# A change to a kernel

A Trainium2 kernel in raw Bass. Each change is traced through the code before it is run; then its result is given, and at the end why.

## The inputs

From the reference program:

~~~python
kernel_name = 'mk_gnn_preln_d1_gnn_r8_2806d4'
_drawn_inputs = setup_inputs
def setup_inputs(seed: int=0):
    np.random.seed(seed)
    _w = jnp.asarray
    def _rec_inputs():
        import jax
        import jax.numpy as jnp
        _gk = jax.random.key(seed)
        x = -0.000202 + 1 * jax.random.normal(jax.random.fold_in(_gk, 1), (12500, 64), jnp.float32)
        src = jax.random.randint(jax.random.fold_in(_gk, 2), (400000,), 0, 12500, jnp.int32)
        dst = jax.random.randint(jax.random.fold_in(_gk, 3), (400000,), 0, 12500, jnp.int32)
        _o = jnp.argsort(dst, stable=True)
        src = src[_o]
        dst = dst[_o]
        return (x, src, dst)
    x, src, dst = _rec_inputs()
    def _L0_gnn_setup():
        import jax, jax.numpy as jnp
        import numpy as np
        N_NODES = 12500
        N_EDGES = 200000
        IN_CH = 64
        OUT_CH = 64
        key = jax.random.key(seed)
        k1, k2, k3, k4 = jax.random.split(key, 4)
        x = jax.random.normal(k1, (N_NODES, IN_CH), dtype=jnp.float32)
        edge_index = jax.random.randint(k2, (2, N_EDGES), 0, N_NODES, dtype=jnp.int64)
        W1 = jax.random.normal(k3, (2 * IN_CH, OUT_CH), dtype=jnp.float32) * (1.0 / np.sqrt(2 * IN_CH))
        b1 = jnp.zeros((OUT_CH,), dtype=jnp.float32)
        W2 = jax.random.normal(k4, (OUT_CH, OUT_CH), dtype=jnp.float32) * (1.0 / np.sqrt(OUT_CH))
        b2 = jnp.zeros((OUT_CH,), dtype=jnp.float32)
        return {'x': x, 'edge_index': edge_index, 'W1': W1, 'b1': b1, 'W2': W2, 'b2': b2}
    _L0_gnn_all = _L0_gnn_setup()
    _L0_gnn_in = {k: v for k, v in _L0_gnn_all.items() if k in ('W1', 'b1', 'W2', 'b2')}
    del _L0_gnn_all
    return {'x': x, 'src': src, 'dst': dst, 'L0_gnn_W1': _L0_gnn_in['W1'], 'L0_gnn_b1': _L0_gnn_in['b1'], 'L0_gnn_W2': _L0_gnn_in['W2'], 'L0_gnn_b2': _L0_gnn_in['b2']}
def setup_inputs(seed=0):
    import zlib
    import numpy as np
    out = dict(_drawn_inputs(seed))
    spreads = {'L0_gnn_b1': (0.0, 0.1), 'L0_gnn_b2': (0.0, 0.1)}
    factors = {}
    for name, (base, spread) in spreads.items():
        noise = np.random.default_rng([zlib.crc32(name.encode()), seed]).standard_normal(out[name].shape)
        drawn = base * np.exp(spread * noise) if base else spread * noise
        out[name] = jnp.asarray(drawn.astype(out[name].dtype))
    for name, factor in factors.items():
        out[name] = (out[name] * factor).astype(out[name].dtype)
    return out
~~~

## The kernel

This version passes the check below. Parts that the changes do not touch are left out, as marked.

~~~python
from contextlib import ExitStack
import concourse.bass as bass
from concourse import mybir
F32 = mybir.dt.float32
BF16 = mybir.dt.bfloat16
FP16 = mybir.dt.float16
I32 = mybir.dt.int32
ALU = mybir.AluOpType
ACT = mybir.ActivationFunctionType
AX_X = mybir.AxisListType.X
FLT_MAX = 3.4028234663852886e38
EPS = 1e-5
P = 128
def edge_conv(nc, x, src, dst, W1, b1, W2, b2, out):
    N, C = x.shape
    E = src.shape[0]
    TILES = E // P
    CHUNK = 12
    RING = 18
    CHUNKS = TILES // CHUNK
    TAIL = TILES - CHUNKS * CHUNK
    assert E == P * TILES and 0 < TAIL <= 8 and TAIL % 2 == 1
    W = CHUNK * C
    GROUP = 8
    GROUPS = (CHUNK + GROUP - 1) // GROUP
    NP = 125
    NJ = N // NP
    SPARE = 96
    SPRAY = 112
    assert NP * NJ == N
    PIECES, PJ = 5, NJ // 5
    BLOCK = 160
    SAMPLES = E // BLOCK
    SCOLS = SAMPLES // NP
    assert SCOLS * NP == SAMPLES
    BLK_RING = 28
    BATCH = 10
    SEARCHES = NJ + 1
    AE_RING = 2
    ZW = 2500
    ZEROS = TILES * C // ZW
    assert ZEROS * ZW == TILES * C
    ZQ = 4
    assert ZEROS % ZQ == 0
    OUT_OF_RANGE = float(1 << 22)
    OCTET = 8
    PAGES = -(-N // (OCTET * P))
    PARTS = 3
    QUARTER = 32
    assert N - (PAGES - 1) * OCTET * P <= OCTET * QUARTER and PARTS * QUARTER <= P
    KEYS_AHEAD, MATCH_AHEAD, PICK_AHEAD, CHOOSE_AHEAD = 5, 4, 3, 2
    FREE = 2
    PRESET_AT = 5
    PREFIX = 14
    FIRST_PICK = PICK_AHEAD
    def picks_in(c):
        return FIRST_PICK <= c < CHUNKS
    def pick_number(c):
        return c - FIRST_PICK
    def picks_below(c):
        return max(0, min(c, CHUNKS) - FIRST_PICK)
    def gathered_tiles(c):
        return (CHUNK - 1 if picks_in(c) else CHUNK) if c < CHUNKS else TAIL
    def gathered_count(c):
        return 16 * sum(gathered_tiles(d) for d in range(c % RING, c + 1, RING))
    BATCHED = 13
    BATCHES = -(-(CHUNKS + 1) // BATCHED)
    SRC_RING = 3
    SPLIT_AHEAD, FLAGS_AHEAD = KEYS_AHEAD + 2, 4
    MARKS = 2 * BATCHED
    assert CHUNKS % BATCHED == 0
    PAGES_FIRST = PAGES // 2 + 1
    with ExitStack() as ctx:
        def sb(name, shape, dt=F32):
            return ctx.enter_context(nc.sbuf_tensor(name, shape, dt))
        def psum(name, shape, dt=F32):
            return ctx.enter_context(nc.psum_tensor(name, shape, dt))
        def sem(name):
            return ctx.enter_context(nc.semaphore(name))
        a_table = nc.dram_tensor("a_table", [N, C], F32).ap()
        b_table = nc.dram_tensor("b_table", [N, C], F32).ap()
        a_edges = nc.dram_tensor("a_edges", [E, C], F32).ap()
        states = nc.dram_tensor("states", [E, C], F32).ap()
        rows = sb("rows", [P, RING, W])
        a_fill = sb("a_fill", [P, AE_RING, W])
        state = sb("state", [P, 2, W])
        zt = sb("zt", [P, GROUPS, 512])
        src_idx = sb("src_idx", [P, SRC_RING, BATCHED, CHUNK], I32)
        same = sb("same", [P, TILES])
        keep = sb("keep", [P, 2, 2, BATCHED * CHUNK])
        dst_all = sb("dst_all", [P, TILES + 1], I32)
        shared = sb("shared", [P, PAGES * PARTS * OCTET * C // 2])
        xs = shared[:, 0:NJ * C].rearrange("p (j c) -> p j c", c=C)
        table = shared[:, :].bitcast(BF16).rearrange("p (g t w) -> p g t w", t=PARTS, w=OCTET * C)
        zero_rows = rows[:, PREFIX:RING, :].rearrange("p s w -> p (s w)")[:, 0:ZW]
        page = a_fill[:, :, :].rearrange("p s w -> p (s w)")[:, 0:2 * OCTET * C].rearrange(
            "p (s w) -> p s w", s=2)
        a_rows = sb("a_rows", [P, NJ, C])
        squares = sb("squares", [P, PJ * C])
        ht = sb("ht", [P, 2, 256])
        blocks = sb("blocks", [P, BLK_RING, BLOCK], I32)
        junk_act = zt[:, :, :].rearrange("p g w -> p (g w)").bitcast(mybir.dt.int8)
        ident = sb("ident", [P, P])
        ones = sb("ones", [P, P])
        w1_raw = sb("w1_raw", [P, 2, C])
        w1_diag = sb("w1_diag", [P, 2, 2, C])
        w2_diag = sb("w2_diag", [P, 2, C])
# ... lines 108 to 158 left out
        ps_m = psum("ps_m", [P, GROUPS, 512])
# ... lines 160 to 168 left out
        zero_row_set = sem("zero_row_set")
# ... lines 170 to 175 left out
        fill_step = sem("fill_step")
        max_step = sem("max_step")
# ... lines 178 to 203 left out
        same_ready = sem("same_ready")
        src_loaded = [sem(f"src_loaded{s}") for s in range(SRC_RING)]
        gathered = [sem(f"gathered{s}") for s in range(RING)]
        a_loaded = [sem(f"a_loaded{s}") for s in range(AE_RING)]
        carry_set = sem("carry_set")
        keep_ready = sem("keep_ready")
        z_ready = sem("z_ready")
        z_turned = sem("z_turned")
        relu_done = sem("relu_done")
        messages = sem("messages")
        state_stored = [sem(f"state_stored{s}") for s in range(2)]
        last_turned = sem("last_turned")
        carry_ready = sem("carry_ready")
# ... lines 217 to 242 left out
        src_lanes = src.rearrange("(p t) -> p t", p=P)
        dst_lanes = dst.rearrange("(p t) -> p t", p=P)
        dst_blocks = dst.rearrange("(b k) -> b k", k=BLOCK)
        a_lanes = a_edges.rearrange("(p t) c -> p (t c)", p=P)
        state_lanes = states.rearrange("(p t) c -> p (t c)", p=P)
        ROW_PARTS = ((0, SPRAY), (SPRAY, NP))
        def at(index, column):
            return bass.IndirectOffsetOnAxis(ap=index[:, column:column + 1], axis=0)
        def pairs(tiles):
            return [(k, min(2, tiles - k)) for k in range(0, tiles, 2)]
        def groups(tiles):
            return [(g, min(GROUP, tiles - g * GROUP)) for g in range((tiles + GROUP - 1) // GROUP)]
        block = ctx.enter_context(nc.Block())
        @block.sync
        def _(sp):
            for a, b in ROW_PARTS:
                sp.dma_start(dst_rows[a:b, :], dst.rearrange("(p k) -> p k", p=NP)[a:b, :]).then_inc(samples_loaded, 16)
            for q in range(PIECES):
                for a, b in ROW_PARTS:
                    sp.dma_start(xs[a:b, q * PJ:(q + 1) * PJ, :],
                                 x_nodes[a:b, q * PJ:(q + 1) * PJ, :]).then_inc(x_loaded[q], 16)
            def load_src(q):
                tiles = min(BATCHED * CHUNK, TILES - q * BATCHED * CHUNK)
                sp.dma_start(src_idx[:, q % SRC_RING, :, :].rearrange("p k t -> p (k t)")[:, 0:tiles],
                             src_lanes[:, q * BATCHED * CHUNK:q * BATCHED * CHUNK + tiles]
                             ).then_inc(src_loaded[q % SRC_RING], 16)
            for q in range(SRC_RING):
                load_src(q)
            sp.dma_start(dst_all[:, 1:], dst_lanes).then_inc(dst_loaded, 16)
            sp.wait_ge(zero_row_set, 1)
            for z in range(ZEROS):
                if z >= ZQ:
                    sp.wait_ge(zeros_stored[z % ZQ], 16 * (z // ZQ))
                sp.dma_start(a_lanes[:, z * ZW:(z + 1) * ZW], zero_rows).then_inc(zeros_stored[z % ZQ], 16)
            for s in range(ZQ):
                sp.wait_ge(zeros_stored[s], 16 * ZEROS // ZQ)
            sp.wait_ge(a_scattered, 16 * NJ)
            sp.wait_ge(page_part, PAGES * PARTS)
            for c in range(CHUNKS + 1):
                if c % BATCHED == 1 and SRC_RING <= c // BATCHED + 2 < BATCHES:
                    q = c // BATCHED + 2
                    over = (q - SRC_RING) * BATCHED + BATCHED - 1
                    sp.wait_ge(gathered[over % RING], gathered_count(over))
                    sp.wait_ge(keys_split, q - SRC_RING + 1)
                    load_src(q)
                tiles = CHUNK if c < CHUNKS else TAIL
                if c >= 1:
                    sp.wait_ge(fill_step, (c - 1) * CHUNK + 1)
                sp.dma_start(a_fill[:, c % AE_RING, 0:tiles * C],
                             a_lanes[:, c * W:c * W + tiles * C]).then_inc(a_loaded[c % AE_RING], 16)
            sp.wait_ge(picked, picks_below(CHUNKS) + FREE)
            sp.wait_ge(head_stored, 16)
            for a, b in ROW_PARTS:
                sp.dma_start(xs[a:b, :, :], x_nodes[a:b, :, :]).then_inc(x_again, 16)
            for g in range(NJ // BATCH):
                sp.wait_ge(out_ready, g + 1)
                for a, b in ROW_PARTS:
                    sp.dma_start(out_nodes[a:b, g * BATCH:(g + 1) * BATCH, :],
                                 a_rows[a:b, g * BATCH:(g + 1) * BATCH, :]).then_inc(out_stored, 16)
            sp.wait_ge(out_stored, 32 * (NJ // BATCH))
        @block.gpsimd
        def _(pool):
            nc.gpsimd.iota(rank_i[:, :], pattern=[[1, P + 1]], base=0, channel_multiplier=0).then_inc(pool_ranks, 1)
            nc.gpsimd.iota(page_i[:, :], pattern=[[P, PAGES]], base=0, channel_multiplier=1).then_inc(pool_ranks, 1)
            nc.gpsimd.iota(nid_i[0:NP, :], pattern=[[1, SEARCHES]], base=0, channel_multiplier=NJ).then_inc(pool_const, 1)
            nc.gpsimd.memset(ones[:, :], 1.0).then_inc(pool_step, 1)
            nc.gpsimd.memset(ident[:, :], 0.0).then_inc(pool_step, 1)
            nc.gpsimd.iota(lane_i[:, 0:1], pattern=[[0, 1]], base=-1, channel_multiplier=TILES).then_inc(pool_const, 1)
# ... lines 311 to 323 left out
            def gather_chunk(c, done=None):
                q, j = divmod(c, BATCHED)
                if j == 0:
                    pool.wait_ge(src_loaded[q % SRC_RING], (q // SRC_RING + 1) * 16)
                for t in range(gathered_tiles(c)):
                    nc.gpsimd.indirect_dma_start(
                        out=rows[:, c % RING, t * C:(t + 1) * C], out_offset=None,
                        in_=b_table, in_offset=at(src_idx[:, q % SRC_RING, j, :], t)).then_inc(done or gathered[c % RING], 16)
            def search(a, b):
                for j in range(a, min(b, SEARCHES)):
                    if j >= BLK_RING:
                        pool.wait_ge(blk_used, j - BLK_RING + 1)
                    nc.gpsimd.indirect_dma_start(
                        out=blocks[:, j % BLK_RING, :], out_offset=None,
                        in_=dst_blocks, in_offset=at(blk_idx, j)).then_inc(blk_loaded[j % BLK_RING], 16)
# ... lines 339 to 346 left out
            def scatter_a(a, b):
                for j in range(a, b):
                    nc.gpsimd.indirect_dma_start(
                        out=a_edges, out_offset=at(first_idx, j), in_=a_rows[:, j, :], in_offset=None,
                        bounds_check=E - 1, oob_is_err=False).then_inc(a_scattered, 16)
# ... lines 352 to 380 left out
        def _(act):
# ... lines 382 to 384 left out
            def count_blocks(until):
                for j in range(counted[0], until):
                    act.wait_ge(blk_loaded[j % BLK_RING], 16 * (j // BLK_RING + 1))
                    if j >= 2:
                        act.wait_ge(blk_used, j - 1)
                    nc.scalar.activation(junk_act[0:NP, j % 2 * BLOCK:(j % 2 + 1) * BLOCK], blocks[0:NP, j % BLK_RING, :],
                                         ACT.Sign, scale=-1.0, bias=nid_half[0:NP, j:j + 1],
                                         accum_out=below[0:NP, j:j + 1]).then_inc(blk_used, 1)
                counted[0] = until
            def square(q):
                act.wait_ge(centred, q + 1)
                if q >= 1:
                    act.wait_ge(var_ready, q)
                nc.scalar.activation(squares[0:NP, :], xs[0:NP, q * PJ:(q + 1) * PJ, :].rearrange("p j c -> p (j c)"),
                                     ACT.Square).then_inc(squared, 1)
            def deviation(q):
                act.wait_ge(var_ready, q + 1)
                nc.scalar.activation(stat[0:NP, q, 3, :], stat[0:NP, q, 2, :], ACT.Sqrt, scale=1.0 / C,
                                     bias=eps[0:NP, :]).then_inc(sd_ready, 1)
# ... lines 404 to 427 left out
            def load_page(g):
                first_row = g * OCTET * P
                full = min(P, (N - first_row) // OCTET)
                part = b_table[first_row:first_row + full * OCTET, :].rearrange("(l e) c -> l (e c)", e=OCTET)
                rest = (N - first_row) % OCTET if full < P else 0
                for top in range(0, PARTS * QUARTER, QUARTER) if g == PAGES - 1 else (0,):
                    act.dma_start(page[top:top + full, g % 2, :], part).then_inc(page_loaded[g % 2], 16)
                    if rest:
                        act.dma_start(page[top + full:top + full + 1, g % 2, 0:rest * C],
                                      b_table[N - rest:N, :].rearrange("(o e) c -> o (e c)", o=1)
                                      ).then_inc(page_loaded[g % 2], 16)
# ... lines 439 to 450 left out
            act.wait_ge(lane_idx_ready, 1)
            nc.scalar.activation(junk_act[:, 0:TILES], dst_all[:, 1:], ACT.Sign, scale=-1.0, bias=lane[:, 0:1],
                                 accum_out=lane[:, 1:2]).then_inc(first_count, 1)
            def flags(q):
                tiles = min(BATCHED * CHUNK, TILES - q * BATCHED * CHUNK)
                now = same[:, q * BATCHED * CHUNK:q * BATCHED * CHUNK + tiles]
                nc.scalar.activation(keep[:, q % 2, 0, 0:tiles], now, ACT.Relu)
                nc.scalar.activation(keep[:, q % 2, 1, 0:tiles], now, ACT.Copy, scale=FLT_MAX).then_inc(keep_ready, 1)
            def spread_keys(c):
                n = pick_number(c)
                q, j = divmod(c, BATCHED)
                act.wait_ge(keys_split, q + 1)
                act.wait_ge(keys_turned, n - 1 + FREE)
                nc.scalar.activation(key_diag[:, n % 2, :], ident_h[:, :], ACT.Copy,
                                     scale=key_octet[:, q % 2, 0, j:j + 1]).then_inc(keys_spread, 1)
            def mask(c):
                n = pick_number(c)
                act.wait_ge(picked, n + 1 + FREE)
                act.wait_ge(octets_marked, c // BATCHED + 1)
                act.wait_ge(chosen, n + FREE)
                for o in range(OCTET):
                    last = nc.scalar.activation(masked[:, o, :], ps_g[:, n % 2, o * C:(o + 1) * C], ACT.Copy,
                                                scale=octet_is[:, c % MARKS, o:o + 1])
                last.then_inc(octet_masked, 1)
            def step(c, k, tiles=CHUNK):
                if (c + FLAGS_AHEAD) % BATCHED == 0 and c >= BATCHED - FLAGS_AHEAD:
                    flags((c + FLAGS_AHEAD) // BATCHED)
                if picks_in(c + KEYS_AHEAD):
                    spread_keys(c + KEYS_AHEAD)
                for g, n in groups(tiles):
                    act.wait_ge(z_turned, c * GROUPS + g + 1)
                    full = n // 2 * P
                    last = nc.scalar.activation(zt[:, g, 0:full], ps_t[:, g, 0:full], ACT.Relu)
                    if n % 2:
                        last = nc.scalar.activation(zt[0:C, g, full:full + P], ps_t[0:C, g, full:full + P], ACT.Relu)
                    last.then_inc(relu_done, 1)
                if picks_in(c + CHOOSE_AHEAD):
                    mask(c + CHOOSE_AHEAD)
                act.wait_ge(max_step, c * CHUNK + tiles + 1)
                act.dma_start(state_lanes[:, c * W:c * W + tiles * C], state[:, k % 2, 0:tiles * C]
                              ).then_inc(state_stored[k % 2], 16)
            for g in range(PAGES):
                page_loads = g // 2 + 1
                if g == PAGES - 1:
                    page_loads += PARTS * (1 + (N % OCTET > 0)) - 1
                act.wait_ge(page_loaded[g % 2], 16 * page_loads)
                for t in range(PARTS):
                    if t >= 1:
                        act.wait_ge(page_left, 1 + g * (PARTS - 1) + t)
                    nc.scalar.activation(table[:, g, t, :], page[:, g % 2, :], ACT.Copy).then_inc(page_part, 1)
                if g + 2 < PAGES:
                    act.wait_ge(page_part, (g + 1) * PARTS)
                    load_page(g + 2)
            act.wait_ge(page_part, PAGES * PARTS)
            for t in range(1, PARTS):
                quarter = slice(t * QUARTER, (t + 1) * QUARTER)
                nc.scalar.activation(table[quarter, PAGES - 1, 0, :], table[quarter, PAGES - 1, t, :],
                                     ACT.Copy).then_inc(table_ready, 1)
            act.wait_ge(same_ready, 1)
            flags(0)
            act.sem_inc(octet_masked, FREE)
            act.sem_inc(keys_spread, FREE)
            for c in range(-KEYS_AHEAD, 0):
                if picks_in(c + KEYS_AHEAD):
                    spread_keys(c + KEYS_AHEAD)
            for c in range(CHUNKS):
                step(c, c)
                if c == PRESET_AT:
                    act.wait_ge(a_scattered, 16 * NJ)
                    nc.scalar.activation(a_rows[0:NP, :, :], b2_rows[0:NP, :].rearrange("p (o c) -> p o c", o=1)
                                         .to_broadcast((NP, NJ, C)), ACT.Copy, scale=-1.0).then_inc(maxima_preset, 1)
            step(CHUNKS, CHUNKS, TAIL)
            act.wait_ge(state_stored[0], 16 * (CHUNKS // 2 + 1))
            act.wait_ge(state_stored[1], 16 * (CHUNKS // 2))
        @block.tensor
        def _(pe):
            pe.wait_ge(samples_marked, 1)
            for m in range(SCOLS):
                nc.tensor.matmul(ps_s[0:NP, 0:SEARCHES], above[0:NP, m, 0:NP], ones_b[0:NP, :], start=m == 0, stop=False)
                last = nc.tensor.matmul(ps_s[0:NP, 0:SEARCHES], inside[0:NP, m, 0:NP], column[0:NP, m, :],
                                        start=False, stop=m == SCOLS - 1)
            last.then_inc(samples_counted, 1)
            pe.wait_ge(pool_const, 3)
            def turn_h(g):
                if 4 * g % PJ == 0:
                    pe.wait_ge(centred, 4 * g // PJ + 1)
                if g >= 2:
                    pe.wait_ge(ht_ready, g - 1)
                for a in range(2):
                    last = nc.tensor.transpose(ps_t[:, g % 2, a * NP:(a + 1) * NP],
                                               xs[0:NP, 4 * g + 2 * a:4 * g + 2 * a + 2, :].rearrange("p j c -> p (j c)"),
                                               ident[0:NP, 0:NP])
                last.then_inc(ht_ps, 1)
            def products(g):
                pe.wait_ge(ht_ready, g + 1)
                if g >= 2:
                    pe.wait_ge(a_ready, g - 1)
                    pe.wait_ge(b_ready, g - 1)
                for a in range(2):
                    last = nc.tensor.matmul(ps_m[0:NP, g % 2, a * 2 * P:(a + 1) * 2 * P], ht[:, g % 2, a * NP:(a + 1) * NP],
                                            w1_diag[:, :, :, :].rearrange("p h w n -> p (h w n)"), start=True, stop=True)
                last.then_inc(ab_ps, 1)
# ... lines 553 to 567 left out
            def turn_keys(c):
                n = pick_number(c)
                pe.wait_ge(keys_spread, n + 1 + FREE)
                pe.wait_ge(keys_matched, n - 1 + FREE)
                nc.tensor.matmul(ps_k[n % 2], ones_h[:, :], key_diag[:, n % 2, :], start=True, stop=True).then_inc(keys_turned, 1)
            def pick(c, pages):
                n = pick_number(c)
                half = n % 2
                if pages[0] == 0:
                    pe.wait_ge(keys_matched, n + 1 + FREE)
                    pe.wait_ge(octet_masked, n - 1 + FREE)
                for g in pages:
                    for t in range(PARTS if g < PAGES - 1 else 1):
                        last = nc.tensor.matmul(ps_g[:, half, :], key_is[:, half, g, :], table[:, g, t, :],
                                                start=(g, t) == (0, 0), stop=g == PAGES - 1)
                if pages[-1] == PAGES - 1:
                    last.then_inc(picked, 1)
            def step(c, k, tiles=CHUNK):
                for g, n in groups(tiles):
                    pe.wait_ge(z_ready, c * GROUPS + g + 1)
                    for a, m in pairs(n):
                        t = g * GROUP + a
                        last = nc.tensor.transpose(ps_t[0:m * C, g, a * C:a * C + P],
                                                   rows[:, k % RING, t * C:(t + m) * C], ident[:, :])
                    last.then_inc(z_turned, 1)
                if picks_in(c + PICK_AHEAD):
                    pick(c + PICK_AHEAD, range(PAGES_FIRST))
                for g, n in groups(tiles):
                    pe.wait_ge(relu_done, c * GROUPS + g + 1)
                    for a, m in pairs(n):
                        last = nc.tensor.matmul(ps_m[:, g, a * C:(a + m) * C], zt[0:m * C, g, a * C:a * C + P],
                                                w2_pair[0:m * C, 0:m * C], start=True, stop=True)
                    last.then_inc(messages, 1)
                if picks_in(c + KEYS_AHEAD):
                    turn_keys(c + KEYS_AHEAD)
                if picks_in(c + PICK_AHEAD):
                    pick(c + PICK_AHEAD, range(PAGES_FIRST, PAGES))
            pe.sem_inc(picked, FREE)
            pe.sem_inc(keys_turned, FREE)
            pe.wait_ge(table_ready, PARTS - 1)
            pe.wait_ge(caps_ready, 1)
            for c in range(-KEYS_AHEAD, 0):
                if picks_in(c + KEYS_AHEAD):
                    turn_keys(c + KEYS_AHEAD)
            for c in range(CHUNKS):
                step(c, c)
            step(CHUNKS, CHUNKS, TAIL)
            pe.wait_ge(max_step, CHUNKS * CHUNK + TAIL + 1)
            nc.tensor.transpose(ps_s[0:C, P:2 * P], state[:, 0, (TAIL - 1) * C:TAIL * C], ident[:, :]).then_inc(last_turned, 1)
            pe.wait_ge(carry_ready, 1)
            nc.tensor.transpose(ps_s[:, 2 * P:2 * P + C], carry_cap[:, :], ident[0:C, 0:C]).then_inc(carry_turned, 1)
        @block.vector
        def _(dve):
            steps = [0]
            def link(instruction):
                steps[0] += 1
                instruction.then_inc(dve_step, 1)
                dve.wait_ge(dve_step, steps[0])
            nc.vector.memset(w2_diag[:, :, :], 0.0).then_inc(w2_cleared, 1)
            nc.vector.memset(zero_rows, 0.0).then_inc(zero_row_set, 1)
            nc.vector.memset(eps[:, :], EPS)
            nc.vector.memset(blk_idx[:, :], 0)
            nc.vector.memset(first_idx[:, :], int(OUT_OF_RANGE))
            nc.vector.memset(last_idx[:, :], int(OUT_OF_RANGE))
            nc.vector.memset(a_rows[SPARE:, :, :], 0.0)
            nc.vector.memset(page[:, :, :], 0.0).then_inc(page_left, 1)
# ... lines 634 to 642 left out
            def nodes(values, n):
                return values[0:NP, 0:n].rearrange("p (o n) -> p o n", o=1).to_broadcast((NP, SCOLS, n))
            def samples(k, n):
                return smp[0:NP, k, :].rearrange("p (m o) -> p m o", o=1).to_broadcast((NP, SCOLS, n))
# ... lines 647 to 654 left out
            dve.wait_ge(pool_const, 3)
            nc.vector.tensor_scalar(nid_half[0:NP, :], nid_i[0:NP, :], -0.5, None, ALU.add).then_inc(consts_set, 1)
            dve.wait_ge(samples_counted, 1)
            link(nc.vector.tensor_scalar(blk[0:NP, :], ps_s[0:NP, 0:SEARCHES], -1.0, 0.0, ALU.add, ALU.max))
            nc.vector.tensor_copy(blk_idx[0:NP, :], blk[0:NP, :]).then_inc(blk_ready, 1)
            def piece(q):
                return xs[0:NP, q * PJ:(q + 1) * PJ, :]
            def spread(values):
                return values.rearrange("p (j o) -> p j o", o=1).to_broadcast((NP, PJ, C))
            def centre(q):
                dve.wait_ge(x_loaded[q], 32)
                s = stat[0:NP, q, :, :]
                link(nc.vector.tensor_reduce(s[:, 0, :], piece(q), AX_X, ALU.add))
                link(nc.vector.tensor_scalar(s[:, 1, :], s[:, 0, :], 1.0 / C, None, ALU.mult))
                nc.vector.tensor_tensor(piece(q), piece(q), spread(s[:, 1, :]), ALU.subtract).then_inc(centred, 1)
            def variance(q):
                dve.wait_ge(squared, q + 1)
                nc.vector.tensor_reduce(stat[0:NP, q, 2, :], squares[0:NP, :].rearrange("p (j c) -> p j c", c=C),
                                        AX_X, ALU.add).then_inc(var_ready, 1)
# ... lines 674 to 714 left out
            nc.vector.scalar_tensor_tensor(first_idx[0:NP, :], empty[0:NP, :], OUT_OF_RANGE, first[0:NP, 0:NJ],
                                           ALU.mult, ALU.add).then_inc(scatter_ready, 1)
            link(nc.vector.tensor_scalar(tmp_n[0:NP, :], first[0:NP, 1:SEARCHES], -1.0, 0.0, ALU.add, ALU.max))
            nc.vector.scalar_tensor_tensor(last_idx[0:NP, :], empty[0:NP, :], OUT_OF_RANGE, tmp_n[0:NP, :],
# ... lines 719 to 721 left out
            link(nc.vector.tensor_copy(lane[:, 5:6], lane_i[:, 0:1]))
            nc.vector.tensor_tensor(lane_i[:, 1:2], lane[:, 4:5], lane[:, 5:6], ALU.add).then_inc(caps_ready, 1)
            nc.vector.tensor_copy(ident_h[:, :], ident[:, :])
            link(nc.vector.tensor_copy(page_keys[:, :], page_i[:, :]))
# ... lines 726 to 737 left out
            dve.sem_inc(chosen, FREE)
            def tiles_of(c):
                return CHUNK if c < CHUNKS else TAIL
            def flag(c, kind, t):
                q, j = divmod(c, BATCHED)
                return keep[:, q % 2, kind, j * CHUNK + t:j * CHUNK + t + 1]
            def fill_ready(c):
                dve.wait_ge(a_loaded[c % AE_RING], (c // AE_RING + 1) * 16)
                dve.wait_ge(keep_ready, c // BATCHED + 1)
            def fill(c, t):
                slot = c % AE_RING
                if t == 0:
                    before = a_fill[:, 1 - slot, W - C:W]
                else:
                    before = a_fill[:, slot, (t - 1) * C:t * C]
                if c * CHUNK + t > 0:
                    dve.wait_ge(fill_step, c * CHUNK + t)
                here = a_fill[:, slot, t * C:(t + 1) * C]
                nc.vector.scalar_tensor_tensor(here, before, flag(c, 0, t), here,
                                               ALU.mult, ALU.add).then_inc(fill_step, 1)
            def add(c):
                dve.wait_ge(fill_step, c * CHUNK + tiles_of(c))
                if c < CHUNKS:
                    dve.wait_ge(gathered[c % RING], gathered_count(c))
                    if picks_in(c):
                        dve.wait_ge(chosen, pick_number(c) + 1 + FREE)
                else:
                    dve.wait_ge(ends_gathered, 16 + 16 * TAIL)
                for g, n in groups(tiles_of(c)):
                    part = slice(g * GROUP * C, (g * GROUP + n) * C)
                    nc.vector.tensor_tensor(rows[:, c % RING, part], rows[:, c % RING, part],
                                            a_fill[:, c % AE_RING, part], ALU.add).then_inc(z_ready, 1)
            def maximum(c, t):
                half = c % 2
                g, r = divmod(t, GROUP)
                if r == 0:
                    dve.wait_ge(messages, c * GROUPS + g + 1)
                if t == 0:
                    before = state[:, 1 - half, W - C:W]
                else:
                    before = state[:, half, (t - 1) * C:t * C]
                dve.wait_ge(max_step, c * CHUNK + t + 1)
                nc.vector.scalar_tensor_tensor(state[:, half, t * C:(t + 1) * C], before,
                                               flag(c, 1, t), ps_m[:, g, r * C:(r + 1) * C],
                                               ALU.min, ALU.max).then_inc(max_step, 1)
            def split_keys(q):
                half = q % 2
                column = src_idx[:, q % SRC_RING, :, CHUNK - 1]
                dve.wait_ge(src_loaded[q % SRC_RING], (q // SRC_RING + 1) * 16)
                link(nc.vector.tensor_scalar(key_bits[:, 0, :], column, 3, None, ALU.logical_shift_right))
                link(nc.vector.tensor_scalar(key_bits[:, 1, :], column, OCTET - 1, None, ALU.bitwise_and))
                if q >= 2:
                    dve.wait_ge(keys_spread, picks_below((q - 1) * BATCHED) + FREE)
                nc.vector.tensor_copy(key_octet[:, half, :, :], key_bits[:, :, :]).then_inc(keys_split, 1)
                dve.wait_ge(keys_split, q + 1)
                if q >= 2:
                    dve.wait_ge(octet_masked, picks_below((q - 1) * BATCHED) + FREE)
                nc.vector.tensor_tensor(
                    octet_is[:, half * BATCHED:(half + 1) * BATCHED, :],
                    octets[:, :].rearrange("p (k o) -> p k o", k=1).to_broadcast((P, BATCHED, OCTET)),
                    key_octet[:, half, 1, :].rearrange("p (k o) -> p k o", o=1).to_broadcast((P, BATCHED, OCTET)),
                    ALU.is_equal).then_inc(octets_marked, 1)
            def match_keys(c):
                n = pick_number(c)
                half = n % 2
                dve.wait_ge(keys_turned, n + 1 + FREE)
                dve.wait_ge(picked, n - 1 + FREE)
                nc.vector.tensor_tensor(
                    key_is[:, half, :, :],
                    ps_k[half].rearrange("p (o e) -> p o e", o=1).to_broadcast((P, PAGES, P)),
                    page_keys[:, :].rearrange("p (g o) -> p g o", o=1).to_broadcast((P, PAGES, P)),
                    ALU.is_equal).then_inc(keys_matched, 1)
            def choose(c):
                dve.wait_ge(octet_masked, pick_number(c) + 1 + FREE)
                nc.vector.tensor_reduce(rows[:, c % RING, W - C:W], masked[:, :, :].rearrange("p o c -> p c o"),
                                        AX_X, ALU.add).then_inc(chosen, 1)
            split_keys(0)
            for c in range(MATCH_AHEAD):
                if picks_in(c):
                    match_keys(c)
            LEAD = 2
            def fill_all(c):
                fill_ready(c)
                for t in range(CHUNK):
                    fill(c, t)
            for s in range(ZQ):
                dve.wait_ge(zeros_stored[s], 16 * ZEROS // ZQ)
            nc.vector.memset(state[:, 1, W - C:W], -FLT_MAX).then_inc(carry_set, 1)
            dve.wait_ge(ends_gathered, 16)
            dve.wait_ge(carry_set, 1)
            fill_all(0)
            add(0)
            fill_all(1)
            for c in range(CHUNKS):
                add(c + 1)
                if (c + SPLIT_AHEAD) % BATCHED == 0 and c + SPLIT_AHEAD < CHUNKS:
                    split_keys((c + SPLIT_AHEAD) // BATCHED)
                if picks_in(c + MATCH_AHEAD):
                    match_keys(c + MATCH_AHEAD)
                filled = tiles_of(c + 2) if c + 2 <= CHUNKS else 0
                if filled:
                    fill_ready(c + 2)
                if c >= 2:
                    dve.wait_ge(state_stored[c % 2], c // 2 * 16)
                for t in range(CHUNK + LEAD):
                    if t == CHUNK - 2 and picks_in(c + CHOOSE_AHEAD):
                        choose(c + CHOOSE_AHEAD)
                    if t < filled:
                        fill(c + 2, t)
                    if t >= LEAD:
                        maximum(c, t - LEAD)
            dve.wait_ge(state_stored[0], CHUNKS // 2 * 16)
            for t in range(TAIL):
                maximum(CHUNKS, t)
            dve.wait_ge(last_turned, 1)
            nc.vector.memset(carry[:, 0:1], -FLT_MAX)
            link(nc.vector.tensor_tensor_scan(carry[:, 1:P], caps[:, 1, 0:P - 1], ps_s[0:C, P:2 * P - 1], -FLT_MAX,
                                              ALU.min, ALU.max))
            nc.vector.tensor_tensor(carry_cap[:, :], carry[:, :], caps[:, 0, :], ALU.min).then_inc(carry_ready, 1)
            dve.wait_ge(carry_turned, 1)
            dve.wait_ge(head_loaded, 16)
            nc.vector.tensor_tensor(head_new[:, :], head[:, :], ps_s[:, 2 * P:2 * P + C], ALU.max).then_inc(head_ready, 1)
            dve.wait_ge(x_again, 32)
            for g in range(NJ // BATCH):
                dve.wait_ge(maxima[g], 16 * BATCH)
                part = a_rows[0:NP, g * BATCH:(g + 1) * BATCH, :]
                link(nc.vector.tensor_tensor(part, part, b2_rows[0:NP, :].rearrange("p (o c) -> p o c", o=1)
                                             .to_broadcast((NP, BATCH, C)), ALU.add))
                nc.vector.tensor_tensor(part, part, xs[0:NP, g * BATCH:(g + 1) * BATCH, :], ALU.add).then_inc(out_ready, 1)
_INS = ["x", "src", "dst", "L0_gnn_W1", "L0_gnn_b1", "L0_gnn_W2", "L0_gnn_b2"]
def kernel(**inputs):
# ... lines 869 to 874 left out
    for name in _INS:
        a = _np.ascontiguousarray(inputs[name])
        arrays[f"in_{name}_dram"] = a
        args.append(nc.dram_tensor(f"in_{name}_dram", a.shape, _mybir.dt.from_np(a.dtype), kind="ExternalInput").ap())
    shape = arrays["in_x_dram"].shape
    args.append(nc.dram_tensor("out_dram", shape, _mybir.dt.float32, kind="ExternalOutput").ap())
# ... lines 881 to 884 left out
~~~

## The check

Each version is built for the chip and then run in the instruction-level simulator with its race detector on. The run must end, and the outputs must be finite and agree with the reference within bounds. A version can fail by a data race, a semaphore race, a deadlock, NaN or inf, wrong values, a read of memory that it has not written, or a refusal by the build. The simulator fills memory that was never written with NaN and refuses most reads of bytes that still belong to an earlier tile.

## Change 1, to the kernel above

~~~diff
--- before.py
+++ after.py
@@ -16,12 +16,13 @@
     E = src.shape[0]
     TILES = E // P
     CHUNK = 12
-    RING = 18
+    RING = 17
     CHUNKS = TILES // CHUNK
     TAIL = TILES - CHUNKS * CHUNK
     assert E == P * TILES and 0 < TAIL <= 8 and TAIL % 2 == 1
     W = CHUNK * C
-    GROUP = 8
+    WORK_RING = 4
+    GROUP = 6
     GROUPS = (CHUNK + GROUP - 1) // GROUP
     NP = 125
     NJ = N // NP
@@ -51,7 +52,7 @@
     KEYS_AHEAD, MATCH_AHEAD, PICK_AHEAD, CHOOSE_AHEAD = 5, 4, 3, 2
     FREE = 2
     PRESET_AT = 5
-    PREFIX = 14
+    PREFIX = 13
     FIRST_PICK = PICK_AHEAD
     def picks_in(c):
         return FIRST_PICK <= c < CHUNKS
@@ -96,9 +97,14 @@
         page = a_fill[:, :, :].rearrange("p s w -> p (s w)")[:, 0:2 * OCTET * C].rearrange(
             "p (s w) -> p s w", s=2)
         a_rows = sb("a_rows", [P, NJ, C])
-        squares = sb("squares", [P, PJ * C])
+        work = sb("work", [P, (WORK_RING + 4) * W])
+        squares = work[:, BLK_RING * BLOCK:BLK_RING * BLOCK + PJ * C]
+        assert BLK_RING * BLOCK + PJ * C <= (WORK_RING + 4) * W
+        flag_rows = work[:, 0:WORK_RING * W].rearrange("p (s w) -> p s w", w=W)
+        fill_cols = work[:, WORK_RING * W:(WORK_RING + 2) * W].rearrange("p (s w) -> p s w", w=W)
+        state_cols = work[:, (WORK_RING + 2) * W:(WORK_RING + 4) * W].rearrange("p (s w) -> p s w", w=W)
         ht = sb("ht", [P, 2, 256])
-        blocks = sb("blocks", [P, BLK_RING, BLOCK], I32)
+        blocks = work[:, 0:BLK_RING * BLOCK].bitcast(I32).rearrange("p (s k) -> p s k", k=BLOCK)
         junk_act = zt[:, :, :].rearrange("p g w -> p (g w)").bitcast(mybir.dt.int8)
         ident = sb("ident", [P, P])
         ones = sb("ones", [P, P])
@@ -207,6 +213,9 @@
         a_loaded = [sem(f"a_loaded{s}") for s in range(AE_RING)]
         carry_set = sem("carry_set")
         keep_ready = sem("keep_ready")
+        flags_spread = sem("flags_spread")
+        fill_turned = sem("fill_turned")
+        state_turned = sem("state_turned")
         z_ready = sem("z_ready")
         z_turned = sem("z_turned")
         relu_done = sem("relu_done")
@@ -246,6 +255,10 @@
         a_lanes = a_edges.rearrange("(p t) c -> p (t c)", p=P)
         state_lanes = states.rearrange("(p t) c -> p (t c)", p=P)
         ROW_PARTS = ((0, SPRAY), (SPRAY, NP))
+        def by_tile(columns, g, n):
+            return columns[:, g * GROUP * C:(g * GROUP + n) * C].rearrange("p (c t) -> p t c", t=n)
+        def steps_below(c):
+            return 2 * GROUPS * c
         def at(index, column):
             return bass.IndirectOffsetOnAxis(ap=index[:, column:column + 1], axis=0)
         def pairs(tiles):
@@ -286,8 +299,10 @@
                     sp.wait_ge(keys_split, q - SRC_RING + 1)
                     load_src(q)
                 tiles = CHUNK if c < CHUNKS else TAIL
-                if c >= 1:
-                    sp.wait_ge(fill_step, (c - 1) * CHUNK + 1)
+                if c == 1:
+                    sp.wait_ge(fill_step, 1)
+                if c >= 2:
+                    sp.wait_ge(fill_turned, c - 1)
                 sp.dma_start(a_fill[:, c % AE_RING, 0:tiles * C],
                              a_lanes[:, c * W:c * W + tiles * C]).then_inc(a_loaded[c % AE_RING], 16)
             sp.wait_ge(picked, picks_below(CHUNKS) + FREE)
@@ -454,8 +469,33 @@
             def flags(q):
                 tiles = min(BATCHED * CHUNK, TILES - q * BATCHED * CHUNK)
                 now = same[:, q * BATCHED * CHUNK:q * BATCHED * CHUNK + tiles]
-                nc.scalar.activation(keep[:, q % 2, 0, 0:tiles], now, ACT.Relu)
+                heads = keep[:, q % 2, 0, 0:tiles:GROUP]
+                nc.scalar.activation(keep[:, q % 2, 0, 0:tiles], now, ACT.Copy, scale=FLT_MAX)
                 nc.scalar.activation(keep[:, q % 2, 1, 0:tiles], now, ACT.Copy, scale=FLT_MAX).then_inc(keep_ready, 1)
+                act.wait_ge(keep_ready, 2 * q + 1)
+                nc.scalar.activation(heads, ones[:, 0:-(-tiles // GROUP)], ACT.Copy, scale=-FLT_MAX).then_inc(keep_ready, 1)
+            def spread_flags(c, tiles):
+                q, j = divmod(c, BATCHED)
+                act.wait_ge(keep_ready, 2 * q + 2)
+                flags_of = keep[:, q % 2, 0, j * CHUNK:j * CHUNK + tiles]
+                for g, n in groups(tiles):
+                    last = nc.scalar.activation(
+                        flag_rows[:, c % WORK_RING, g * GROUP * C:(g * GROUP + n) * C].rearrange("p (c t) -> p c t", t=n),
+                        flags_of[:, g * GROUP:g * GROUP + n].rearrange("p (c t) -> p c t", c=1).to_broadcast((P, C, n)),
+                        ACT.Copy)
+                last.then_inc(flags_spread, 1)
+            def turn_fill(c, tiles):
+                act.wait_ge(a_loaded[c % AE_RING], (c // AE_RING + 1) * 16)
+                if c >= 2:
+                    act.wait_ge(z_ready, (c - 1) * GROUPS)
+                for g, n in groups(tiles):
+                    last = nc.scalar.activation(
+                        by_tile(fill_cols[:, c % 2, :], g, n),
+                        a_fill[:, c % AE_RING, g * GROUP * C:(g * GROUP + n) * C].rearrange("p (t c) -> p t c", c=C),
+                        ACT.Copy)
+                last.then_inc(fill_turned, 1)
+            def tiles_of(c):
+                return CHUNK if c < CHUNKS else TAIL
             def spread_keys(c):
                 n = pick_number(c)
                 q, j = divmod(c, BATCHED)
@@ -486,7 +526,18 @@
                     last.then_inc(relu_done, 1)
                 if picks_in(c + CHOOSE_AHEAD):
                     mask(c + CHOOSE_AHEAD)
-                act.wait_ge(max_step, c * CHUNK + tiles + 1)
+                if c + 3 <= CHUNKS:
+                    spread_flags(c + 3, tiles_of(c + 3))
+                    turn_fill(c + 3, tiles_of(c + 3))
+                act.wait_ge(max_step, steps_below(c) + 2 * len(groups(tiles)) + 1)
+                if c >= 2:
+                    act.wait_ge(state_stored[k % 2], c // 2 * 16)
+                for g, n in groups(tiles):
+                    last = nc.scalar.activation(
+                        state[:, k % 2, g * GROUP * C:(g * GROUP + n) * C].rearrange("p (t c) -> p t c", c=C),
+                        by_tile(state_cols[:, c % 2, :], g, n), ACT.Copy)
+                last.then_inc(state_turned, 1)
+                act.wait_ge(state_turned, c + 1)
                 act.dma_start(state_lanes[:, c * W:c * W + tiles * C], state[:, k % 2, 0:tiles * C]
                               ).then_inc(state_stored[k % 2], 16)
             for g in range(PAGES):
@@ -513,6 +564,9 @@
             for c in range(-KEYS_AHEAD, 0):
                 if picks_in(c + KEYS_AHEAD):
                     spread_keys(c + KEYS_AHEAD)
+            for c in range(3):
+                spread_flags(c, CHUNK)
+                turn_fill(c, CHUNK)
             for c in range(CHUNKS):
                 step(c, c)
                 if c == PRESET_AT:
@@ -595,7 +649,8 @@
                 for g, n in groups(tiles):
                     pe.wait_ge(relu_done, c * GROUPS + g + 1)
                     for a, m in pairs(n):
-                        last = nc.tensor.matmul(ps_m[:, g, a * C:(a + m) * C], zt[0:m * C, g, a * C:a * C + P],
+                        here = ps_m[:, g, 0:n * C].rearrange("p (c t) -> p t c", t=n)[:, a:a + m, :]
+                        last = nc.tensor.matmul(here, zt[0:m * C, g, a * C:a * C + P],
                                                 w2_pair[0:m * C, 0:m * C], start=True, stop=True)
                     last.then_inc(messages, 1)
                 if picks_in(c + KEYS_AHEAD):
@@ -612,7 +667,7 @@
             for c in range(CHUNKS):
                 step(c, c)
             step(CHUNKS, CHUNKS, TAIL)
-            pe.wait_ge(max_step, CHUNKS * CHUNK + TAIL + 1)
+            pe.wait_ge(state_turned, CHUNKS + 1)
             nc.tensor.transpose(ps_s[0:C, P:2 * P], state[:, 0, (TAIL - 1) * C:TAIL * C], ident[:, :]).then_inc(last_turned, 1)
             pe.wait_ge(carry_ready, 1)
             nc.tensor.transpose(ps_s[:, 2 * P:2 * P + C], carry_cap[:, :], ident[0:C, 0:C]).then_inc(carry_turned, 1)
@@ -624,7 +679,7 @@
                 instruction.then_inc(dve_step, 1)
                 dve.wait_ge(dve_step, steps[0])
             nc.vector.memset(w2_diag[:, :, :], 0.0).then_inc(w2_cleared, 1)
-            nc.vector.memset(zero_rows, 0.0).then_inc(zero_row_set, 1)
+            nc.vector.memset(zero_rows, -FLT_MAX).then_inc(zero_row_set, 1)
             nc.vector.memset(eps[:, :], EPS)
             nc.vector.memset(blk_idx[:, :], 0)
             nc.vector.memset(first_idx[:, :], int(OUT_OF_RANGE))
@@ -741,22 +796,30 @@
             def flag(c, kind, t):
                 q, j = divmod(c, BATCHED)
                 return keep[:, q % 2, kind, j * CHUNK + t:j * CHUNK + t + 1]
+            def last_row(columns):
+                return by_tile(columns, GROUPS - 1, GROUP)[:, GROUP - 1, :]
             def fill_ready(c):
-                dve.wait_ge(a_loaded[c % AE_RING], (c // AE_RING + 1) * 16)
-                dve.wait_ge(keep_ready, c // BATCHED + 1)
-            def fill(c, t):
-                slot = c % AE_RING
-                if t == 0:
-                    before = a_fill[:, 1 - slot, W - C:W]
+                dve.wait_ge(flags_spread, c + 1)
+                dve.wait_ge(fill_turned, c + 1)
+            def fill_head(c, g, n):
+                here = by_tile(fill_cols[:, c % 2, :], g, n)[:, 0, :]
+                if c == 0 and g == 0:
+                    before = a_fill[:, AE_RING - 1, W - C:W]
+                elif g == 0:
+                    before = last_row(fill_cols[:, 1 - c % 2, :])
                 else:
-                    before = a_fill[:, slot, (t - 1) * C:t * C]
-                if c * CHUNK + t > 0:
-                    dve.wait_ge(fill_step, c * CHUNK + t)
-                here = a_fill[:, slot, t * C:(t + 1) * C]
-                nc.vector.scalar_tensor_tensor(here, before, flag(c, 0, t), here,
-                                               ALU.mult, ALU.add).then_inc(fill_step, 1)
+                    before = by_tile(fill_cols[:, c % 2, :], g - 1, GROUP)[:, GROUP - 1, :]
+                if c + g > 0:
+                    dve.wait_ge(fill_step, steps_below(c) + 2 * g)
+                nc.vector.scalar_tensor_tensor(here, before, flag(c, 1, g * GROUP), here,
+                                               ALU.min, ALU.max).then_inc(fill_step, 1)
+            def fill_scan(c, g, n):
+                part = slice(g * GROUP * C, (g * GROUP + n) * C)
+                dve.wait_ge(fill_step, steps_below(c) + 2 * g + 1)
+                nc.vector.tensor_tensor_scan(fill_cols[:, c % 2, part], flag_rows[:, c % WORK_RING, part],
+                                             fill_cols[:, c % 2, part], -FLT_MAX, ALU.min, ALU.max).then_inc(fill_step, 1)
             def add(c):
-                dve.wait_ge(fill_step, c * CHUNK + tiles_of(c))
+                dve.wait_ge(fill_step, steps_below(c) + 2 * len(groups(tiles_of(c))))
                 if c < CHUNKS:
                     dve.wait_ge(gathered[c % RING], gathered_count(c))
                     if picks_in(c):
@@ -765,21 +828,23 @@
                     dve.wait_ge(ends_gathered, 16 + 16 * TAIL)
                 for g, n in groups(tiles_of(c)):
                     part = slice(g * GROUP * C, (g * GROUP + n) * C)
-                    nc.vector.tensor_tensor(rows[:, c % RING, part], rows[:, c % RING, part],
-                                            a_fill[:, c % AE_RING, part], ALU.add).then_inc(z_ready, 1)
-            def maximum(c, t):
-                half = c % 2
-                g, r = divmod(t, GROUP)
-                if r == 0:
-                    dve.wait_ge(messages, c * GROUPS + g + 1)
-                if t == 0:
-                    before = state[:, 1 - half, W - C:W]
+                    here = rows[:, c % RING, part].rearrange("p (t c) -> p t c", c=C)
+                    nc.vector.tensor_tensor(here, here, by_tile(fill_cols[:, c % 2, :], g, n), ALU.add).then_inc(z_ready, 1)
+            def max_head(c, g, n):
+                dve.wait_ge(messages, c * GROUPS + g + 1)
+                here = ps_m[:, g, 0:n * C].rearrange("p (c t) -> p t c", t=n)[:, 0, :]
+                if g == 0:
+                    before = last_row(state_cols[:, 1 - c % 2, :])
                 else:
-                    before = state[:, half, (t - 1) * C:t * C]
-                dve.wait_ge(max_step, c * CHUNK + t + 1)
-                nc.vector.scalar_tensor_tensor(state[:, half, t * C:(t + 1) * C], before,
-                                               flag(c, 1, t), ps_m[:, g, r * C:(r + 1) * C],
+                    before = by_tile(state_cols[:, c % 2, :], g - 1, GROUP)[:, GROUP - 1, :]
+                dve.wait_ge(max_step, steps_below(c) + 2 * g + 1)
+                nc.vector.scalar_tensor_tensor(here, before, flag(c, 1, g * GROUP), here,
                                                ALU.min, ALU.max).then_inc(max_step, 1)
+            def max_scan(c, g, n):
+                part = slice(g * GROUP * C, (g * GROUP + n) * C)
+                dve.wait_ge(max_step, steps_below(c) + 2 * g + 2)
+                nc.vector.tensor_tensor_scan(state_cols[:, c % 2, part], flag_rows[:, c % WORK_RING, part],
+                                             ps_m[:, g, 0:n * C], -FLT_MAX, ALU.min, ALU.max).then_inc(max_step, 1)
             def split_keys(q):
                 half = q % 2
                 column = src_idx[:, q % SRC_RING, :, CHUNK - 1]
@@ -815,14 +880,14 @@
             for c in range(MATCH_AHEAD):
                 if picks_in(c):
                     match_keys(c)
-            LEAD = 2
             def fill_all(c):
                 fill_ready(c)
-                for t in range(CHUNK):
-                    fill(c, t)
+                for g, n in groups(CHUNK):
+                    fill_head(c, g, n)
+                    fill_scan(c, g, n)
             for s in range(ZQ):
                 dve.wait_ge(zeros_stored[s], 16 * ZEROS // ZQ)
-            nc.vector.memset(state[:, 1, W - C:W], -FLT_MAX).then_inc(carry_set, 1)
+            nc.vector.memset(last_row(state_cols[:, 1, :]), -FLT_MAX).then_inc(carry_set, 1)
             dve.wait_ge(ends_gathered, 16)
             dve.wait_ge(carry_set, 1)
             fill_all(0)
@@ -834,21 +899,24 @@
                     split_keys((c + SPLIT_AHEAD) // BATCHED)
                 if picks_in(c + MATCH_AHEAD):
                     match_keys(c + MATCH_AHEAD)
-                filled = tiles_of(c + 2) if c + 2 <= CHUNKS else 0
+                filled = dict(groups(tiles_of(c + 2))) if c + 2 <= CHUNKS else {}
                 if filled:
                     fill_ready(c + 2)
                 if c >= 2:
-                    dve.wait_ge(state_stored[c % 2], c // 2 * 16)
-                for t in range(CHUNK + LEAD):
-                    if t == CHUNK - 2 and picks_in(c + CHOOSE_AHEAD):
-                        choose(c + CHOOSE_AHEAD)
-                    if t < filled:
-                        fill(c + 2, t)
-                    if t >= LEAD:
-                        maximum(c, t - LEAD)
-            dve.wait_ge(state_stored[0], CHUNKS // 2 * 16)
-            for t in range(TAIL):
-                maximum(CHUNKS, t)
+                    dve.wait_ge(state_turned, c - 1)
+                for g, n in groups(CHUNK):
+                    if g in filled:
+                        fill_head(c + 2, g, filled[g])
+                    max_head(c, g, n)
+                    if g in filled:
+                        fill_scan(c + 2, g, filled[g])
+                    max_scan(c, g, n)
+                if picks_in(c + CHOOSE_AHEAD):
+                    choose(c + CHOOSE_AHEAD)
+            dve.wait_ge(state_turned, CHUNKS - 1)
+            for g, n in groups(TAIL):
+                max_head(CHUNKS, g, n)
+                max_scan(CHUNKS, g, n)
             dve.wait_ge(last_turned, 1)
             nc.vector.memset(carry[:, 0:1], -FLT_MAX)
             link(nc.vector.tensor_tensor_scan(carry[:, 1:P], caps[:, 1, 0:P - 1], ps_s[0:C, P:2 * P - 1], -FLT_MAX,
~~~

### Trace

1. The diff in order.
   - Constants: `RING` 18→17, `WORK_RING = 4`, `GROUP` 8→6, `PREFIX` 14→13.
   - `squares` and `blocks` become views of one buffer `work`, beside `flag_rows`, `fill_cols`, `state_cols`.
   - New semaphores: `flags_spread`, `fill_turned`, `state_turned`. New helpers: `by_tile`, `steps_below`.
   - SP: loads of `a_fill` wait on `fill_turned` from c = 2.
   - ACT: `flags` writes ±FLT_MAX and group heads of −FLT_MAX. `spread_flags` and `turn_fill` are new. `step` runs them for c+3 and turns `state_cols` into `state`.
   - PE: message matmuls write `ps_m` channel-major. The last transpose waits on `state_turned`.
   - DVE: `zero_rows` holds −FLT_MAX. Fill and maximum become head plus scan, `add` reads `fill_cols`, and `choose` comes after the scans.

2. Sizes. C = 64, W = 768, TILES = 3125, CHUNKS = 260, TAIL = 5. GROUPS = (12+5)//6 = 2, as before. A group is 384 fp32 and fits the 512 of a bank. `groups(5)` is one group. `zero_rows` has 4·768 = 3072 ≥ 2500 columns. `junk_act` has 4096 bytes ≥ 3125. `work` is 8·768 = 6144 floats, and `BLK_RING * BLOCK + PJ * C` = 4480+1280 = 5760 fits. Net SBUF: +6144 −5760 −768 = −384 floats, so it shrinks.

3. Aliases in `work`. Could `spread_flags(0)` hit `blocks` in use? ACT itself reads the blocks in `count_blocks` after `blk_loaded`, and it waits for `blk_used` to reach `SEARCHES`, which counts those reads, before its later writes, so these follow the reads. `squares` at 4480..5760 is read by `variance`, and `deviation` has waited `var_ready` on ACT. Some of the callers lie in omitted lines; the printed ones give no conflict.

4. Arithmetic. A_edges cells hold −FLT_MAX except scattered rows, so `max(min(before, flag), here)` carries a row forward where the flag is +FLT_MAX. Heads of −FLT_MAX reset the scan at each channel, since the view is (c t). The head instruction applies the true flag from kind 1 beforehand. 12 is a multiple of 6, so `0:tiles:GROUP` lands on each chunk's group starts. The overlapping head write waits `keep_ready` 2q+1. Values are sound.

5. Operands. The matmul output is [128, m, 64] with steps 1 and n in one bank, fp32. `max_head` takes one PSUM input (`here`) and one SBUF input, and writes fp32. `max_scan` likewise has one PSUM input. The Trainium skill's PSUM page allows at most one PSUM tensor input for VectorE. Legal.

6. Reuse of `ps_m`. May PE write bank g for c+1 while `max_scan(c, g)` reads? PE waits `relu_done` of c+1, which ACT posts after `act.wait_ge(max_step, steps_below(c) + 2 * len(groups(tiles)) + 1)`. For c = 0 that is 5: the base of 1 (implied by the old waits) plus four steps. Ordered.

7. Reuse of `flag_rows`. Step c writes slot (c+3)%4, which held c−1. ACT's wait in step c−1 covers all max steps of c−1, and its fill scan came earlier on DVE. Each slot is free. For c = 0 slot 3 is fresh.

8. `state_cols` and `state`. `max_head(c)` writes PSUM, and `max_scan(c)` writes slot c%2 after `state_turned` ≥ c−1, so chunk c−2 has been turned. ACT rewrites `state` after `state_stored[k%2]` ≥ c//2·16, and its DMA waits `state_turned` ≥ c+1. For the last, c = 260, the wait is 2080 on slot 0, matching 130 stores. Closed.

9. `a_fill`. Load 1 overwrites the seed row in slot 1, waiting `fill_step` ≥ 1, which is `fill_head(0,0)`, its only reader. Load c waits `fill_turned` ≥ c−1, so chunk c−2 has been copied. Closed.

10. Progress. Start: ACT runs `turn_fill(0)`, `turn_fill(1)`, then `turn_fill(2)` waits `z_ready` ≥ 2, which `add(0)` gives before DVE needs `fill_turned` ≥ 3. Middle, c = 50: DVE does `add(51)`, then needs `turn_fill(52)`, issued in ACT step 49 ahead of its `max_step` wait and needing only `add(50)` from DVE. `choose(52)` needs `mask(52)` from ACT step 50, before that step's `max_step` wait. Last: `turn_fill(260)` is in step 257 and needs 518 of `z_ready`. No cycle.

11. `fill_cols` has two slots. `turn_fill(c)` writes slot c%2, previously chunk c−2, guarded by `act.wait_ge(z_ready, (c - 1) * GROUPS)`, i.e. `add(c-2)` complete. Is `add(c-2)` the last reader of that slot? No: `fill_head(c-1, 0)` takes `before = last_row(fill_cols[:, 1 - c % 2, :])`, for chunk c−1 the last row of chunk c−2.

12. Startup by hand. DVE order: `fill_all(0)`, `add(0)` (`z_ready` = 2), `fill_all(1)`. `fill_head(1,0)` reads the last row of `fill_cols` slot 0. ACT's `turn_fill(2)` writes all of slot 0 after `a_loaded[0]` ≥ 32 and `z_ready` ≥ 2. Load 2 depends on `fill_turned` ≥ 1 and SP's earlier `fill_step` ≥ 1, neither of which follows `fill_head(1,0)` (`fill_step` 5). Nothing orders the two.

13. Does another chain close it in the loop? ACT step 0: `turn_fill(3)` writes slot 1 after `z_ready` ≥ 4, given by `add(1)`. On DVE, `add(1)` is followed by `match_keys(4)`, 13·128 = 1664 elements, then `fill_ready(2)`, then `fill_head(2,0)` reading slot 1's last row. ACT may write inside that gap. Middle, step 50: ACT has waited `max_step` only for chunk 49, `z_turned` for 50, `picked` and `chosen` for earlier picks, and `z_ready` ≥ 104. `fill_head(52,0)` comes after `add(51)` in DVE iteration 50. `a_loaded` of load 53 goes back to `fill_turned` ≥ 52, ACT's own work. No wait on `fill_step` exists in ACT's printed step. The read is unordered with the write for every chunk up to the last turn.

14. Consequence. If the write wins, `before` is chunk c+3's raw row instead of the carried row, so values would be wrong too. The pair shares bytes across two engines with no semaphore between, and the race detector meets it around chunk 1 or 2, long before outputs are compared.

15. Weighing: sizes, operands, progress, `ps_m`, `flag_rows`, `a_fill` and `state` close. The two-slot `fill_cols` does not: its release counts `add`, but the following chunk's head reads later. Wrong values are possible but come second. The forecast is a data race on `fill_cols` between `turn_fill(c+1)` and `fill_head(c,0)`.

Verdict before the run: it fails with a data race (chance of passing: 4 in 100).

### Result

The version failed with a data race.

~~~text
RaceCondition: Single-core race (core 0)
WRITE(work) without proper synchronization with prior op READ(work) which is DVE instruction #212, but this WRITE is only synchronized with DVE instructions through #211.
Prior Instruction I-35071 : DVE TensorScalarPtr wait:S[fill_step]>=4 out=[dt.float32@work_set+3840:[[6144, 128], [6, 64]]] in=[dt.float32@work_set+3461:[[6144, 128], [6, 64]], dt.float32@keep_set+168:[[624, 128], [1, 1]], dt.float32@work_set+3840:[[6144, 128], [6, 64]]] op0=AluOpType.min reverse0=False op1=AluOpType.max reverse1=False apply_transpose=False is_tensor_scalar_addr=False is_scalar_tensor_tensor=True is_tensor_tensor_scan=False negate_second_output=False  update:S[fill_step]++1
Current Instruction I-11419 : ACT Activation out=[dt.float32@work_set+3456:[[6144, 128], [1, 6], [6, 64]]] in=[dt.float32@a_fill_set+384:[[1536, 128], [1, 384]], 0, 1, 0] func=ActivationFunctionType.Copy  update:S[fill_turned]++1
~~~

## Trying a fix

Steps 11 to 13 found this. DVE #212 is `fill_head(1,0)`: it waits for `fill_step` 4 and reads from 3461 in `work`. ACT's `turn_fill(2)` overwrites from 3456, group 1 of slot 0. The release must also count that head, `fill_step` 5.

~~~diff
--- before.py
+++ after.py
@@ -489,4 +489,5 @@
                 if c >= 2:
                     act.wait_ge(z_ready, (c - 1) * GROUPS)
+                    act.wait_ge(fill_step, steps_below(c - 1) + 1)
                 for g, n in groups(tiles):
                     last = nc.scalar.activation(
~~~

The new wait needs `fill_head(c-1,0)`, the last reader of the overwritten slot; the `z_ready` wait stays for `add(c-2)`. The added risk is deadlock. In DVE iteration c−3 that head follows `turn_fill(c-1)` and `state_turned` ≥ c−4, both from earlier ACT steps, and precedes `max_head`, so no cycle appears. The two `state_cols` slots are released through `state_turned` and, for the last row that `max_head` reads, through DVE's own `max_step` waits, and need no added wait. A hidden fault in left-out lines remains possible; a pass is likely. Chance of passing: 87 in 100.

The patched version passed the check.

The run confirms that the added `fill_step` wait cures the fault; it was not run on a chip. The wait counts the first head of chunk c−1 and not its scan, so it adds no more order than that head needs. It gives up some overlap: `turn_fill(c)` can no longer run beside the `match_keys` that stands between `add(c-2)` and that head. The `z_ready` wait alone is what change 1 had, and that failed; the `fill_step` wait was not tried without it.

## Why change 1 failed

The rule comes from the Trainium skill's overview: engines are ordered only through semaphores. In the passing kernel SP refilled `a_fill` behind `sp.wait_ge(fill_step, (c - 1) * CHUNK + 1)`, which counted chunk c−1's first fill. The change moved the reuse to ACT without that wait. A chip would be exposed to harm too: a raw row could replace the carried one (not run).

The trace in hindsight. The forecast of the data race was right. Steps 11 and 12 decided it, with "Is `add(c-2)` the last reader of that slot? No" and then the exact pair of instructions.

Step 13 is false in one phrase, "`picked` and `chosen` for earlier picks": `mask(52)` has n = 49 and waits `picked` ≥ 52, chunk 52's own pick; only `chosen` ≥ 51 stops at chunk 51. The finding stands, since `match_keys(52)`, which that pick needs, runs in DVE iteration 48, before `fill_head(52, 0)` in iteration 50.

Step 3 rested partly on left-out callers. The patched version's pass, with only the wait added, supports what steps 2 to 10 concluded, in the simulator.

To carry over. When one engine refills a buffer slot that another engine reads, the refill must be ordered, by a semaphore wait or a chain of them, after every read of the slot's old contents. A carried recurrence adds a reader that is easy to miss: here the next chunk's head reads the old slot's last row after the consumer of the whole chunk.
